# A change to a kernel

A Trainium2 kernel in raw Bass. Each change is traced through the code before it is run; then its result is given, and at the end why.

## The inputs

From the reference program:

~~~python
kernel_name = 'mk_adj_resnorm_d4_adj_r2_f84c0d'
~~~

The reference program's inputs, by name, type and shape:

~~~text
x: float32 [4096, 128]
adj: float32 [4096, 4096]
L0_gnn_w_global: float32 [1]
L0_gnn_w_local: float32 [4096]
L0_gnn_W_agg: float32 [128, 128]
L1_gnn_H_v: float32 [128, 1]
L2_gnn_W1: float32 [128, 16]
L2_gnn_W2: float32 [16, 128, 128]
L2_gnn_b: float32 [16, 128]
L3_gnn_W: float32 [128, 128]
L3_gnn_b: float32 [128]
~~~

## The kernel

This version passes the check below. Parts that the changes do not touch are left out, as marked.

~~~python
from contextlib import ExitStack
import concourse.bass as bass
from concourse import mybir
F32 = mybir.dt.float32
F32R = mybir.dt.float32r
BF16 = mybir.dt.bfloat16
ALU = mybir.AluOpType
ACT = mybir.ActivationFunctionType
P = 128
N = 4096
D = 128
TILES = N // P
GT = 4
GN = GT * P
GROUPS = N // GN
SLOT = 2048
RING = 8
PN = 2 * P
CHUNKS = RING
K = 16
EPS = 1e-5
BIG = 2.0 ** 80
def build(nc, x, adj_rows, adj_cols, w_global, w_local, w_agg, h_v, w1, w2, b2, w3t, b3, out):
    with ExitStack() as ctx:
        def sb(name, shape, dt=F32):
            return ctx.enter_context(nc.sbuf_tensor(name, shape, dt))
        def sem(name):
            return ctx.enter_context(nc.semaphore(name))
        KB = 1024
        arena = nc.sbuf_usable_end // 32 * 32 - 176 * KB
        def place(name, at_kb, shape, dt=F32):
            return nc.alloc_sbuf_tensor_at(name, shape, dt, offset=arena + at_kb * KB)
        XA = place("XA", 0, [P, TILES * D])
        XB = place("XB", 16, [P, TILES * D])
        SG = place("SG", 32, [P, TILES * D])
        h_hi = place("h_hi", 16, [P, TILES * D], F32R)
        h_lo = place("h_lo", 32, [P, TILES * D], F32R)
        ring = place("ring", 48, [P, RING, SLOT])
        eT = place("eT", 112, [P, 2, TILES, PN])
        a_hi = place("a_hi", 112, [P, 2, SLOT], F32R)
        a_lo = place("a_lo", 128, [P, 2, SLOT], F32R)
        w2_hi = place("w2_hi", 112, [D, K * D], F32R)
        w2_lo = place("w2_lo", 120, [D, K * D], F32R)
        terms = place("terms", 128, [P, K, D])
        s_hi = place("s_hi", 144, [P, TILES * D], F32R)
        s_lo = place("s_lo", 160, [P, TILES * D], F32R)
        w2_sb = sb("w2_sb", [P, K * D])
        penalty = w2_sb[:, :].bitcast(BF16)
        acc_sb = sb("acc_sb", [P, 4, GN])
        y = sb("y", [P, GT, D])
        xn = sb("xn", [P, GT, D])
        xT_sb = sb("xT_sb", [P, GN])
        tT_hi = sb("tT_hi", [P, P], F32R)
        tT_lo = sb("tT_lo", [P, P], F32R)
        ident = sb("ident", [P, P])
        wagg_sb = sb("wagg_sb", [D, D])
        w3t_sb = sb("w3t_sb", [D, D])
        w1_sb = sb("w1_sb", [D, K])
        w1_hi = sb("w1_hi", [D, K], F32R)
        w1_lo = sb("w1_lo", [D, K], F32R)
# ... lines 61 to 77 left out
        node_all = sb("node_all", [P, TILES * K])
        node_cur = sb("node_cur", [P, K])
        node4 = sb("node4", [P, GT * K])
        nodeT_sb = sb("nodeT_sb", [K, GN])
        acc = ctx.enter_context(nc.psum_tensor("acc", [P, 4, GN], F32))
        turn = ctx.enter_context(nc.psum_tensor("turn", [P, 2, GN], F32))
        nat = ctx.enter_context(nc.psum_tensor("nat", [P, GN], F32))
        xT = ctx.enter_context(nc.psum_tensor("xT", [P, GN], F32))
        nodeps = xT[:, 256:256 + K]
        landed = [sem(f"landed{i}") for i in range(RING)]
        x_landed = [sem(f"x_landed{i}") for i in range(CHUNKS)]
        small_landed = sem("small_landed")
        w2_landed = sem("w2_landed")
        stored = sem("stored")
        hi_done = sem("hi_done")
        lo_done = sem("lo_done")
        slot_used = sem("slot_used")
        x_hi_done = sem("x_hi_done")
        x_lo_done = sem("x_lo_done")
        ident_zero = sem("ident_zero")
# ... lines 98 to 103 left out
        acc_saved = sem("acc_saved")
        nat_done = sem("nat_done")
        nat_read = sem("nat_read")
# ... lines 107 to 133 left out
        p_xT = sem("p_xT")
        p_hi = sem("p_hi")
        p_lo = sem("p_lo")
        p_node = sem("p_node")
        p_node_saved = sem("p_node_saved")
        p_hw = sem("p_hw")
        p_hw_read = sem("p_hw_read")
        mix_done = sem("mix_done")
        mix_hi = sem("mix_hi")
        mix_lo = sem("mix_lo")
        node4_done = sem("node4_done")
        nodeT_done = sem("nodeT_done")
        nodeT_saved = sem("nodeT_saved")
        CUT2, CUT3 = 64, 96
        USED2, USED2B, USED3 = 64, 96, 128
        def cols(buf, start, width):
            return buf[:, start:start + width] if isinstance(start, int) else buf[:, bass.ds(start, width)]
        def tile(buf, t):
            return cols(buf, t * D, D)
        def group(buf, g):
            return cols(buf, g * GN, GN)
        def bank_of(b):
            return acc[:, b, :] if isinstance(b, int) else acc[:, bass.ds(b, 1), :].rearrange("p o n -> p (o n)")
# ... lines 157 to 160 left out
        def _(sp):
            def load(c, src, n, after=None, value=None):
                if after is not None:
                    sp.wait_ge(after, value)
                sp.dma_start(ring[:, c, :].rearrange("p (a n) -> p a n", a=src.shape[1]), src).then_inc(landed[c], 16)
            def columns(g, c):
                if isinstance(g, int):
                    return adj_cols[g:g + 1, :, c * SLOT:(c + 1) * SLOT].rearrange("o p n -> p o n")
                return adj_cols[bass.ds(g, 1), :, c * SLOT:(c + 1) * SLOT].rearrange("o p n -> p o n")
            def wide(t):
                part = slice(t * GN, (t + 1) * GN) if isinstance(t, int) else bass.ds(t * GN, GN)
                return adj_cols[0:4, :, part].rearrange("g p n -> p g n")
            def rows(t, half):
                return adj_rows[bass.ds(t, 1), :, half * SLOT:(half + 1) * SLOT].rearrange("o p n -> p o n")
            for c in range(CHUNKS):
                sp.dma_start(group(XA, c), group(x, c)).then_inc(x_landed[c], 16)
                load(c, columns(0, c), 0)
            with sp.Fori(1, GROUPS) as g:
                for c in range(CHUNKS):
                    load(c, columns(g, c), g, lo_done, g * RING + (c + 1 - RING))
            for c in range(CHUNKS):
                load(c, rows(c // 2, c % 2), GROUPS, lo_done, GROUPS * RING + (c + 1 - RING))
            with sp.Fori(1, GROUPS) as g:
                for c in range(CHUNKS):
                    load(c, rows(g * GT + c // 2, c % 2), g + GROUPS, turned, (g - 1) * (GT * CHUNKS) + 4 * (c + 1))
# ... lines 186 to 188 left out
                load(c, wide(c), 16, turned, (GROUPS - 1) * (GT * CHUNKS) + 4 * (c + 1))
            with sp.Fori(1, 4) as m:
                for c in range(CHUNKS):
                    load(c, wide(m * CHUNKS + c), m + 16, slot_used, (m - 1) * RING + (USED2 + c + 1))
            for c in range(CHUNKS):
                load(c, columns(4, c), 20, slot_used, 3 * RING + (USED2 + c + 1))
            with sp.Fori(5, GROUPS) as g:
                for c in range(CHUNKS):
                    load(c, columns(g, c), g + 16, lo_done, (g - 5) * RING + (CUT2 + c + 1))
            with sp.Fori(0, 4) as m:
                for c in range(CHUNKS):
                    load(c, wide(m * CHUNKS + c), m + 24, lo_done, m * RING + (CUT3 - RING + c + 1))
            with sp.Fori(4, GROUPS) as g:
                for c in range(CHUNKS):
                    load(c, columns(g, c), g + 24, lo_done, g * RING + (CUT3 - RING + c + 1))
            with sp.Fori(0, GROUPS) as g:
                sp.wait_ge(x_done, g + (3 * GROUPS + 1))
                sp.dma_start(out[bass.ds(g, 1), :, :, :].rearrange("o t p d -> p (o t) d"),
# ... lines 207 to 209 left out
        def _(pool):
            pool.memset(ident[:, :], 0.0).then_inc(ident_zero, 1)
            pool.memset(minus_half[:, :], -0.5).then_inc(consts, 1)
            pool.memset(ones_row[:, :], 1.0).then_inc(consts, 1)
            pool.wait_ge(ident_zero, 1)
            pool.affine_select(out=ident[:, :], in_=ident[:, :], compare_op=ALU.not_equal, fill=1.0, base=0,
                               pattern=[[-1, P]], channel_multiplier=1).then_inc(consts, 1)
            pool.wait_ge(consts, 3)
            with pool.Fori(0, 4 * GROUPS) as e:
                pool.wait_ge(var_done, e + 1)
                pool.tensor_tensor(rstd[:, :], var4[:, :], minus_half[:, :], ALU.pow).then_inc(rstd_done, 1)
        @block.scalar
        def _(act):
            for dst, src in ((wagg_sb[:, :], w_agg), (gate[:, 0:TILES], w_local), (gate[:, TILES:TILES + 1], w_global),
                             (hv_sb[:, :], h_v), (w1_sb[:, :], w1), (b2_sb[:, :], b2), (w3t_sb[:, :], w3t),
                             (b3_sb[:, :], b3)):
                act.dma_start(dst, src).then_inc(small_landed, 16)
            def high(c, rounds, free, b):
                act.wait_ge(landed[c], rounds * 16)
                if free is not None:
                    act.wait_ge(slot_used, free)
                act.activation(a_hi[:, b, :], ring[:, c, :], ACT.Copy).then_inc(hi_done, 1)
            def save_acc(complete, value, bank, k=0, turned_back=None):
                act.wait_ge(complete, value)
                if turned_back is not None:
                    act.wait_ge(nat_done, turned_back)
                act.activation(acc_sb[:, k, :], bank, ACT.Copy).then_inc(acc_saved, 1)
# ... lines 237 to 244 left out
            def save_scores(g):
                act.wait_ge(small_done, g + 1)
                act.activation(group(SG, g), turn[:, 0, :], ACT.Copy, scale=1.0 / BIG).then_inc(small_saved, 1)
            for c in range(CHUNKS):
                act.wait_ge(x_landed[c], 16)
                act.activation(group(s_hi, c), group(XA, c), ACT.Copy).then_inc(x_hi_done, 1)
                high(c, 1, c - 1 if c >= 2 else None, c % 2)
            act.wait_ge(small_landed, 16 * 8)
            act.activation(gate[:, :], gate[:, :], ACT.Exp, scale=-1.0).then_inc(gate_exp, 1)
            act.activation(w1_hi[:, :], w1_sb[:, :], ACT.Copy).then_inc(w1_hi_done, 1)
            def layer0(g):
                first = isinstance(g, int)
                for c in range(CHUNKS):
                    high(c, g + 1, g * RING + (c - 1), c % 2)
                    if c == 1:
                        save_acc(slot_used, g * RING, bank_of(0 if first else (g - 1) % 4),
                                 turned_back=None if first else g - 1)
                        if not first:
                            save_scores(g - 2)
                    if c == 6:
                        keep_xn(g - 1, group(XB, g - 1))
                    if c == 7:
                        save_xT(g - 1, first=first)
            layer0(1)
            with act.Fori(2, GROUPS) as g:
                layer0(g)
            last = GROUPS - 1
            save_acc(slot_used, GROUPS * RING, bank_of(last % 4), turned_back=last)
            save_scores(last - 1)
            save_xT(last)
            save_scores(last)
# ... lines 276 to 301 left out
            act.wait_ge(w2_landed, 16)
            act.wait_ge(weighed, 2 * GROUPS - 1)
            act.activation(w2_hi[:, :], w2_sb[:, :], ACT.Copy).then_inc(w2_hi_done, 1)
            def tile_high(t):
                act.wait_ge(p_xT, t + 1)
                if not (isinstance(t, int) and t == 0):
                    act.wait_ge(p_hw, t * 4)
                act.activation(tT_hi[:, :], xT[:, 0:P], ACT.Copy).then_inc(p_hi, 1)
            def mixture_high(t):
                act.wait_ge(mix_done, t + 1)
                act.activation(tile(s_hi, t), tile(SG, t), ACT.Copy).then_inc(mix_hi, 1)
            tile_high(0)
            save_acc(weighed, 2 * GROUPS, acc[:, 3, :], turned_back=2 * GROUPS - 1)
            with act.Fori(1, TILES) as t:
                tile_high(t)
                mixture_high(t - 1)
            mixture_high(TILES - 1)
            def node_in(g, first=False):
                if not first:
                    act.wait_ge(nodeT_done, g)
                act.activation(node4[:, :], cols(node_all, g * (GT * K), GT * K), ACT.Copy).then_inc(node4_done, 1)
            def node_turned(g):
                act.wait_ge(nodeT_done, g + 1)
                act.wait_ge(nat_done, g + 2 * GROUPS)
                act.activation(nodeT_sb[:, :], xT[0:K, :], ACT.Copy).then_inc(nodeT_saved, 1)
            def h_high(g):
                act.wait_ge(small_done, g + (GROUPS + 1))
                act.activation(group(h_hi, g), turn[:, 0, :], ACT.Copy).then_inc(small_saved, 1)
            def layer2(g):
                first = isinstance(g, int)
                for c in range(CHUNKS):
                    free = None if first and c < 2 else (g - 4) * RING + (USED2B + c - 1)
                    high(c, g + 17, free, c % 2)
                    if c == 0:
                        node_in(g - 4, first=first)
                    if c == 1:
                        save_acc(slot_used, USED2B, bank_of(g - 4), turned_back=g - 4 + 2 * GROUPS)
                        node_turned(g - 4)
                        if not first:
                            h_high(g - 5)
                    if c == 6:
                        keep_xn(g - 4 + 2 * GROUPS, group(XA, g - 4))
                    if c == 7:
                        save_xT(g - 4 + GROUPS)
# ... lines 346 to 348 left out
                layer2(g)
            act.wait_ge(nat_done, 2 * GROUPS + 4)
            for k in range(3):
                save_acc(slot_used, USED2B + (k + 1) * RING, acc[:, k, :], k)
            for t in range(2 * RING):
                high(t % RING, 25 + t // RING, USED3 + t - 1, t % 2)
                k = 4 + t // 4
                if t == 1:
                    save_acc(slot_used, USED3, acc[:, 3, :], 3)
                if t % 4 == 0:
                    h_high(k - 1)
                    node_in(k)
# ... lines 361 to 365 left out
            h_high(7)
            with act.Fori(2, 4) as m:
                for c in range(CHUNKS):
                    high(c, m + 25, m * RING + (USED3 + c - 1), c % 2)
            with act.Fori(4, GROUPS - 1) as g:
                for c in range(CHUNKS):
                    high(c, g + 25, g * RING + (USED3 + c - 1), c % 2)
                    if c in (1, 4):
                        e = (g - 4) * 2 + c // 4
                        save_acc(slot_used, g * RING + USED3, bank_of(e % 4), c // 4, turned_back=e + (3 * GROUPS - 1))
            for c in range(CHUNKS):
                high(c, GROUPS - 1 + 25, (GROUPS - 1) * RING + (USED3 + c - 1), c % 2)
                if c == 1:
                    save_acc(slot_used, USED3 + 7 * RING, acc[:, 2, :], 2)
            save_acc(slot_used, USED3 + 8 * RING, acc[:, 3, :], 3)
        @block.tensor
        def _(pe):
            pe.wait_ge(consts, 3)
            def three(dst, x_hi, x_lo, m_hi, m_lo, start, stop):
                pe.matmul(dst, x_hi, m_hi, start=start, stop=False)
                pe.matmul(dst, x_hi, m_lo, start=False, stop=False)
                return pe.matmul(dst, x_lo, m_hi, start=False, stop=stop)
            def group_chunk(cut, c, hi, lo, bank):
                pe.wait_ge(lo_done, cut)
                for a in range(4):
                    t = 4 * c + a
                    mm = three(bank, tile(hi, t), tile(lo, t), a_hi[:, c % 2, a * GN:(a + 1) * GN],
                               a_lo[:, c % 2, a * GN:(a + 1) * GN], t == 0, t == TILES - 1)
                mm.then_inc(slot_used, 1)
            def turn_back(e, k, weight, extra=False):
                pe.wait_ge(acc_saved, e + 1)
                if not (isinstance(e, int) and e == 0):
                    pe.wait_ge(nat_read, e)
                for q in range(GT):
                    mm = pe.matmul(nat[:, q * D:(q + 1) * D], acc_sb[:, k, q * P:(q + 1) * P], weight[:, :],
                                   start=True, stop=not extra)
                    if extra:
                        mm = pe.matmul(nat[:, q * D:(q + 1) * D], nodeT_sb[:, q * P:(q + 1) * P], b2_sb[:, :],
                                       start=False, stop=True)
                mm.then_inc(nat_done, 1)
# ... lines 406 to 414 left out
                pe.matmul(turn[:, 0, :], hv_wide[:, :], xT_sb[:, :], start=True, stop=True).then_inc(small_done, 1)
            for c in range(CHUNKS):
                pe.wait_ge(x_lo_done, c + 1)
                group_chunk(c + 1, c, s_hi, s_lo, acc[:, 0, :])
            pe.wait_ge(small_landed, 16 * 8)
            pe.wait_ge(hv_ready, 1)
            def layer0(g, four_ago=True):
                if four_ago:
                    pe.wait_ge(acc_saved, g - 3)
                for c in range(CHUNKS):
                    group_chunk(g * RING + (c + 1), c, s_hi, s_lo, bank_of(g % 4))
                    if c == 1:
                        turn_back(g - 1, 0, wagg_sb)
                    if c == 6:
                        turn_x(g - 1)
                    if c == 7:
                        scores(g - 1)
# ... lines 432 to 474 left out
            def turn_tile(t):
                if t >= TILES - GT:
                    pe.wait_ge(x_done, 2 * GROUPS)
                elif t == 0:
                    pe.wait_ge(x_done, 2 * GROUPS - 2)
                elif t == TILES - 2 * GT:
                    pe.wait_ge(x_done, 2 * GROUPS - 1)
                if t >= 1:
                    pe.wait_ge(p_lo, t)
                pe.transpose(xT[:, 0:P], tile(XA, t), ident[:, :]).then_inc(p_xT, 1)
            def node(t):
                pe.wait_ge(p_lo, t + 1)
                if t >= 1:
                    pe.wait_ge(p_node_saved, t)
                three(nodeps, tT_hi[:, :], tT_lo[:, :], w1_hi[:, :], w1_lo[:, :], True, True).then_inc(p_node, 1)
            def bases(t, c):
                n = 4 * t + c
                if n >= 2:
                    pe.wait_ge(p_hw_read, n - 1)
                part = slice(c * GN, (c + 1) * GN)
                three(turn[:, c % 2, :], tT_hi[:, :], tT_lo[:, :], w2_hi[:, part], w2_lo[:, part],
                      True, True).then_inc(p_hw, 1)
            turn_tile(0)
            weigh(GROUPS - 1, 1, range(TILES), acc[:, 3, :])
            pe.wait_ge(w1_cut, 1)
            pe.wait_ge(w2_cut, 1)
            for t in range(2):
                if t:
                    turn_tile(t)
                node(t)
                for c in range(4):
                    bases(t, c)
            turn_back(2 * GROUPS - 1, 0, ident)
            pe.wait_ge(acc_saved, 2 * GROUPS)
            for t in range(TILES):
                if t + 2 < TILES:
                    turn_tile(t + 2)
                pe.wait_ge(landed[t % RING], 16 * (2 * GROUPS + t // RING + 1))
                pe.wait_ge(mix_done, t + 1)
                for k in range(4):
                    mm = pe.matmul(acc[:, k, :], tile(SG, t), ring[:, t % RING, k * GN:(k + 1) * GN],
                                   start=(t == 0), stop=(t == TILES - 1))
                    if k == 3:
                        mm.then_inc(slot_used, 1)
                    if t + 2 < TILES:
                        if k == 0:
                            node(t + 2)
# ... lines 522 to 539 left out
            def layer2(g):
                for c in range(CHUNKS):
                    if c == 0:
                        turn_node(g - 4)
                        pe.wait_ge(acc_saved, g + (2 * GROUPS - 3))
                    group_chunk((g - 4) * RING + (CUT2 + c + 1), c, s_hi, s_lo, bank_of(g - 4))
                    if c == 1:
                        pe.wait_ge(nodeT_saved, g - 3)
                        turn_back(g + (2 * GROUPS - 4), 0, ident, extra=True)
                    if c == 6:
                        turn_x(g + (2 * GROUPS - 4))
                    if c == 7:
                        project(g - 4)
# ... lines 553 to 557 left out
            for t in range(TILES):
# ... lines 559 to 568 left out
                        turn_x(k + 2 * GROUPS)
                if t % 4 == 0:
                    pe.wait_ge(h_lo_done, t // GT + 1)
                pe.wait_ge(lo_done, CUT3 + t + 1)
                for a, (st, mv_) in enumerate(((h_hi, a_hi), (h_hi, a_lo), (h_lo, a_hi))):
                    for b in range(4):
                        mm = pe.matmul(acc[:, b, :], tile(st, t), mv_[:, t % 2, b * GN:(b + 1) * GN],
                                       start=(t == 0 and a == 0), stop=(t == TILES - 1 and a == 2))
                mm.then_inc(slot_used, 1)
            with pe.Fori(4, GROUPS - 1) as g:
                for c in range(CHUNKS):
                    if c == 0:
                        pe.wait_ge(acc_saved, (g - 4) * 2 + (3 * GROUPS + 1))
                    group_chunk(g * RING + (CUT3 + c + 1), c, h_hi, h_lo, bank_of(g - 4))
                    if c in (2, 5):
                        turn_back((g - 4) * 2 + (3 * GROUPS + c // 4), c // 4, ident)
            for c in range(CHUNKS):
                group_chunk((GROUPS - 1) * RING + (CUT3 + c + 1), c, h_hi, h_lo, acc[:, 3, :])
                if c == 2:
                    turn_back(3 * GROUPS + 6, 2, ident)
            turn_back(3 * GROUPS + 7, 3, ident)
        @block.vector
        def _(dve):
            flat_y = y[:, :, :].rearrange("p t d -> p (t d)")
            def low(c, cut, b):
                dve.wait_ge(hi_done, cut)
                dve.tensor_tensor(a_lo[:, b, :], ring[:, c, :], a_hi[:, b, :].bitcast(F32),
                                  ALU.subtract).then_inc(lo_done, 1)
            def norm_stats(e):
                for q in range(GT):
                    bn = dve.bn_stats(stats[:, q, :], y[:, q, :])
# ... lines 600 to 618 left out
            for c in range(CHUNKS):
                dve.wait_ge(x_hi_done, c + 1)
                dve.tensor_tensor(group(s_lo, c), group(XA, c), group(s_hi, c).bitcast(F32),
                                  ALU.subtract).then_inc(x_lo_done, 1)
                low(c, c + 1, c % 2)
            dve.wait_ge(small_landed, 16 * 8)
            dve.tensor_copy(hv_wide[:, :], hv_sb[:, 0:1].to_broadcast([D, P])).then_inc(hv_ready, 1)
            dve.wait_ge(w1_hi_done, 1)
# ... lines 627 to 651 left out
            def layer0(g):
                first = isinstance(g, int)
                for c in range(CHUNKS):
                    low(c, g * RING + (c + 1), c % 2)
                    if c == 2:
                        residual0(g - 1)
                    if c == 3:
                        stats0(g - 1)
                    if c == 4:
                        norm_var(g - 1)
                    if c == 5:
                        if not first:
                            dve.wait_ge(xn_kept, g - 1)
                        norm_out(g - 1, in_xn)
# ... lines 666 to 733 left out
            inverse(GROUPS - 1)
            dve.wait_ge(w2_hi_done, 1)
            dve.tensor_tensor(w2_lo[:, :], w2_sb[:, :], w2_hi[:, :].bitcast(F32), ALU.subtract).then_inc(w2_cut, 1)
            def tile_low(t):
                dve.wait_ge(p_hi, t + 1)
                dve.tensor_tensor(tT_lo[:, :], xT[:, 0:P], tT_hi[:, :].bitcast(F32), ALU.subtract).then_inc(p_lo, 1)
            def mixture(t):
                dve.wait_ge(p_node, t + 1)
                dve.tensor_copy(node_cur[:, :], nodeps)
                dve.tensor_copy(cols(node_all, t * K, K), nodeps).then_inc(p_node_saved, 1)
                dve.wait_ge(p_node_saved, t + 1)
                for c in range(4):
                    dve.wait_ge(p_hw, t * 4 + (c + 1))
                    dve.tensor_tensor(terms[:, 4 * c:4 * c + 4, :],
                                      turn[:, c % 2, :].rearrange("p (k f) -> p k f", k=4),
                                      node_cur[:, 4 * c:4 * c + 4].rearrange("p (k o) -> p k o", o=1).to_broadcast([P, 4, D]),
                                      ALU.mult).then_inc(p_hw_read, 1)
                dve.wait_ge(p_hw_read, t * 4 + 4)
                dve.tensor_reduce(tile(SG, t), terms[:, :, :].rearrange("p k f -> p f k"),
                                  mybir.AxisListType.X, ALU.add).then_inc(mix_done, 1)
            def mixture_low(t):
                dve.wait_ge(mix_hi, t + 1)
                dve.tensor_tensor(tile(s_lo, t), tile(SG, t), tile(s_hi, t).bitcast(F32),
                                  ALU.subtract).then_inc(mix_lo, 1)
            tile_low(0)
            mixture(0)
            tile_low(1)
            mixture(1)
            mixture_low(0)
            finish1(GROUPS - 1)
            with dve.Fori(2, TILES) as t:
                tile_low(t)
                mixture(t)
                mixture_low(t - 1)
            mixture_low(TILES - 1)
            def residual2(g):
                e = g + 2 * GROUPS
# ... lines 771 to 774 left out
            def h_low(g):
                dve.wait_ge(small_saved, g + (GROUPS + 1))
                dve.tensor_tensor(group(h_lo, g), turn[:, 0, :], group(h_hi, g).bitcast(F32),
                                  ALU.subtract).then_inc(h_lo_done, 1)
# ... lines 779 to 782 left out
            def layer2(g):
                first = isinstance(g, int)
                for c in range(CHUNKS):
                    low(c, (g - 4) * RING + (CUT2 + c + 1), c % 2)
                    if c == 1 and not first:
                        h_low(g - 5)
                    if c == 2:
                        residual2(g - 4)
                    if c == 3:
                        dve.wait_ge(nat_read, g + (2 * GROUPS - 3))
                        norm_stats(g + (2 * GROUPS - 4))
                    if c == 4:
                        norm_var(g + (2 * GROUPS - 4))
                    if c == 5:
                        out2(g - 4)
            layer2(4)
            with dve.Fori(5, GROUPS) as g:
                layer2(g)
            for t in range(2 * RING):
                low(t % RING, CUT3 + t + 1, t % 2)
                k = 4 + t // 4
                if t % 4 == 0:
                    h_low(k - 1)
# ... lines 806 to 812 left out
            h_low(7)
            with dve.Fori(2, 4) as m:
                for c in range(CHUNKS):
                    low(c, m * RING + (CUT3 + c + 1), c % 2)
            def residual3(g):
                e = g + 3 * GROUPS
                dve.wait_ge(x_done, e)
# ... lines 820 to 824 left out
            dve.wait_ge(xn_kept, 2 * GROUPS)
            def layer3(g, epilogues):
                for c in range(CHUNKS):
                    low(c, g * RING + (CUT3 + c + 1), c % 2)
                    if c >= 2 and (c - 2) // 3 < len(epilogues):
                        e = epilogues[(c - 2) // 3]
                        if c in (2, 5):
# ... lines 832 to 844 left out
_OUT = (GROUPS, GT, P, D)
def kernel(**inputs):
# ... lines 847 to 867 left out
    for name, value in laid.items():
        value = np.ascontiguousarray(value)
        arrays[f"in_{name}"] = value
        args.append(nc.dram_tensor(f"in_{name}", value.shape, mybir.dt.from_np(value.dtype), kind="ExternalInput").ap())
    args.append(nc.dram_tensor("out", _OUT, F32, kind="ExternalOutput").ap())
# ... lines 873 to 876 left out
~~~

## The check

Each version is built for the chip and then run in the instruction-level simulator with its race detector on. The run must end, and the outputs must be finite and agree with the reference within bounds. A version can fail by a data race, a semaphore race, a deadlock, NaN or inf, wrong values, a read of memory that it has not written, or a refusal by the build. The simulator fills memory that was never written with NaN and refuses most reads of bytes that still belong to an earlier tile.

## Change 1, to the kernel above

~~~diff
--- before.py
+++ after.py
@@ -16,6 +16,8 @@
 SLOT = 2048
 RING = 8
 PN = 2 * P
+CUT = SLOT // 2
+ROUND = 2 * RING
 CHUNKS = RING
 K = 16
 EPS = 1e-5
@@ -37,8 +39,8 @@
         h_lo = place("h_lo", 32, [P, TILES * D], F32R)
         ring = place("ring", 48, [P, RING, SLOT])
         eT = place("eT", 112, [P, 2, TILES, PN])
-        a_hi = place("a_hi", 112, [P, 2, SLOT], F32R)
-        a_lo = place("a_lo", 128, [P, 2, SLOT], F32R)
+        a_hi = place("a_hi", 112, [P, 4, CUT], F32R)
+        a_lo = place("a_lo", 128, [P, 4, CUT], F32R)
         w2_hi = place("w2_hi", 112, [D, K * D], F32R)
         w2_lo = place("w2_lo", 120, [D, K * D], F32R)
         terms = place("terms", 128, [P, K, D])
@@ -50,8 +52,8 @@
         y = sb("y", [P, GT, D])
         xn = sb("xn", [P, GT, D])
         xT_sb = sb("xT_sb", [P, GN])
-        tT_hi = sb("tT_hi", [P, P], F32R)
-        tT_lo = sb("tT_lo", [P, P], F32R)
+        tT_hi = sb("tT_hi", [P, 2, P], F32R)
+        tT_lo = sb("tT_lo", [P, 2, P], F32R)
         ident = sb("ident", [P, P])
         wagg_sb = sb("wagg_sb", [D, D])
         w3t_sb = sb("w3t_sb", [D, D])
@@ -91,7 +93,7 @@
         stored = sem("stored")
         hi_done = sem("hi_done")
         lo_done = sem("lo_done")
-        slot_used = sem("slot_used")
+        used = sem("used")
         x_hi_done = sem("x_hi_done")
         x_lo_done = sem("x_lo_done")
         ident_zero = sem("ident_zero")
@@ -144,8 +146,11 @@
         node4_done = sem("node4_done")
         nodeT_done = sem("nodeT_done")
         nodeT_saved = sem("nodeT_saved")
-        CUT2, CUT3 = 64, 96
-        USED2, USED2B, USED3 = 64, 96, 128
+        CUT2 = GROUPS * ROUND
+        CUT3 = CUT2 + 4 * ROUND
+        USED2 = CUT2
+        USED2B = USED2 + TILES
+        USED3 = USED2B + 4 * ROUND
         def cols(buf, start, width):
             return buf[:, start:start + width] if isinstance(start, int) else buf[:, bass.ds(start, width)]
         def tile(buf, t):
@@ -177,9 +182,9 @@
                 load(c, columns(0, c), 0)
             with sp.Fori(1, GROUPS) as g:
                 for c in range(CHUNKS):
-                    load(c, columns(g, c), g, lo_done, g * RING + (c + 1 - RING))
+                    load(c, columns(g, c), g, lo_done, g * ROUND + (2 * (c + 1) - ROUND))
             for c in range(CHUNKS):
-                load(c, rows(c // 2, c % 2), GROUPS, lo_done, GROUPS * RING + (c + 1 - RING))
+                load(c, rows(c // 2, c % 2), GROUPS, lo_done, (GROUPS - 1) * ROUND + 2 * (c + 1))
             with sp.Fori(1, GROUPS) as g:
                 for c in range(CHUNKS):
                     load(c, rows(g * GT + c // 2, c % 2), g + GROUPS, turned, (g - 1) * (GT * CHUNKS) + 4 * (c + 1))
@@ -189,18 +194,18 @@
                 load(c, wide(c), 16, turned, (GROUPS - 1) * (GT * CHUNKS) + 4 * (c + 1))
             with sp.Fori(1, 4) as m:
                 for c in range(CHUNKS):
-                    load(c, wide(m * CHUNKS + c), m + 16, slot_used, (m - 1) * RING + (USED2 + c + 1))
+                    load(c, wide(m * CHUNKS + c), m + 16, used, (m - 1) * RING + (USED2 + c + 1))
             for c in range(CHUNKS):
-                load(c, columns(4, c), 20, slot_used, 3 * RING + (USED2 + c + 1))
+                load(c, columns(4, c), 20, used, 3 * RING + (USED2 + c + 1))
             with sp.Fori(5, GROUPS) as g:
                 for c in range(CHUNKS):
-                    load(c, columns(g, c), g + 16, lo_done, (g - 5) * RING + (CUT2 + c + 1))
+                    load(c, columns(g, c), g + 16, lo_done, (g - 5) * ROUND + (CUT2 + 2 * (c + 1)))
             with sp.Fori(0, 4) as m:
                 for c in range(CHUNKS):
-                    load(c, wide(m * CHUNKS + c), m + 24, lo_done, m * RING + (CUT3 - RING + c + 1))
+                    load(c, wide(m * CHUNKS + c), m + 24, lo_done, m * ROUND + (CUT3 - ROUND + 2 * (c + 1)))
             with sp.Fori(4, GROUPS) as g:
                 for c in range(CHUNKS):
-                    load(c, columns(g, c), g + 24, lo_done, g * RING + (CUT3 - RING + c + 1))
+                    load(c, columns(g, c), g + 24, lo_done, g * ROUND + (CUT3 - ROUND + 2 * (c + 1)))
             with sp.Fori(0, GROUPS) as g:
                 sp.wait_ge(x_done, g + (3 * GROUPS + 1))
                 sp.dma_start(out[bass.ds(g, 1), :, :, :].rearrange("o t p d -> p (o t) d"),
@@ -224,11 +229,13 @@
                              (hv_sb[:, :], h_v), (w1_sb[:, :], w1), (b2_sb[:, :], b2), (w3t_sb[:, :], w3t),
                              (b3_sb[:, :], b3)):
                 act.dma_start(dst, src).then_inc(small_landed, 16)
-            def high(c, rounds, free, b):
+            def high(c, rounds, before):
                 act.wait_ge(landed[c], rounds * 16)
-                if free is not None:
-                    act.wait_ge(slot_used, free)
-                act.activation(a_hi[:, b, :], ring[:, c, :], ACT.Copy).then_inc(hi_done, 1)
+                for h in range(2):
+                    if before is not None and not (isinstance(before, int) and before + h < 4):
+                        act.wait_ge(used, before + (h - 3))
+                    act.activation(a_hi[:, (2 * c + h) % 4, :], ring[:, c, h * CUT:(h + 1) * CUT],
+                                   ACT.Copy).then_inc(hi_done, 1)
             def save_acc(complete, value, bank, k=0, turned_back=None):
                 act.wait_ge(complete, value)
                 if turned_back is not None:
@@ -248,16 +255,16 @@
             for c in range(CHUNKS):
                 act.wait_ge(x_landed[c], 16)
                 act.activation(group(s_hi, c), group(XA, c), ACT.Copy).then_inc(x_hi_done, 1)
-                high(c, 1, c - 1 if c >= 2 else None, c % 2)
+                high(c, 1, 2 * c)
             act.wait_ge(small_landed, 16 * 8)
             act.activation(gate[:, :], gate[:, :], ACT.Exp, scale=-1.0).then_inc(gate_exp, 1)
             act.activation(w1_hi[:, :], w1_sb[:, :], ACT.Copy).then_inc(w1_hi_done, 1)
             def layer0(g):
                 first = isinstance(g, int)
                 for c in range(CHUNKS):
-                    high(c, g + 1, g * RING + (c - 1), c % 2)
+                    high(c, g + 1, g * ROUND + 2 * c)
                     if c == 1:
-                        save_acc(slot_used, g * RING, bank_of(0 if first else (g - 1) % 4),
+                        save_acc(used, g * ROUND, bank_of(0 if first else (g - 1) % 4),
                                  turned_back=None if first else g - 1)
                         if not first:
                             save_scores(g - 2)
@@ -269,7 +276,7 @@
             with act.Fori(2, GROUPS) as g:
                 layer0(g)
             last = GROUPS - 1
-            save_acc(slot_used, GROUPS * RING, bank_of(last % 4), turned_back=last)
+            save_acc(used, GROUPS * ROUND, bank_of(last % 4), turned_back=last)
             save_scores(last - 1)
             save_xT(last)
             save_scores(last)
@@ -302,19 +309,22 @@
             act.wait_ge(w2_landed, 16)
             act.wait_ge(weighed, 2 * GROUPS - 1)
             act.activation(w2_hi[:, :], w2_sb[:, :], ACT.Copy).then_inc(w2_hi_done, 1)
-            def tile_high(t):
+            def tile_high(t, b):
                 act.wait_ge(p_xT, t + 1)
-                if not (isinstance(t, int) and t == 0):
-                    act.wait_ge(p_hw, t * 4)
-                act.activation(tT_hi[:, :], xT[:, 0:P], ACT.Copy).then_inc(p_hi, 1)
+                if not (isinstance(t, int) and t < 2):
+                    act.wait_ge(p_hw, t * 4 - 4)
+                act.activation(tT_hi[:, b, :], xT[:, b * P:(b + 1) * P], ACT.Copy).then_inc(p_hi, 1)
             def mixture_high(t):
                 act.wait_ge(mix_done, t + 1)
                 act.activation(tile(s_hi, t), tile(SG, t), ACT.Copy).then_inc(mix_hi, 1)
-            tile_high(0)
+            tile_high(0, 0)
+            tile_high(1, 1)
             save_acc(weighed, 2 * GROUPS, acc[:, 3, :], turned_back=2 * GROUPS - 1)
-            with act.Fori(1, TILES) as t:
-                tile_high(t)
-                mixture_high(t - 1)
+            with act.Fori(1, TILES // 2) as u:
+                for b in range(2):
+                    tile_high(u * 2 + b, b)
+                    mixture_high(u * 2 + (b - 2))
+            mixture_high(TILES - 2)
             mixture_high(TILES - 1)
             def node_in(g, first=False):
                 if not first:
@@ -330,12 +340,11 @@
             def layer2(g):
                 first = isinstance(g, int)
                 for c in range(CHUNKS):
-                    free = None if first and c < 2 else (g - 4) * RING + (USED2B + c - 1)
-                    high(c, g + 17, free, c % 2)
+                    high(c, g + 17, None if first and c < 2 else (g - 4) * ROUND + (USED2B + 2 * c))
                     if c == 0:
                         node_in(g - 4, first=first)
                     if c == 1:
-                        save_acc(slot_used, USED2B, bank_of(g - 4), turned_back=g - 4 + 2 * GROUPS)
+                        save_acc(used, USED2B, bank_of(g - 4), turned_back=g - 4 + 2 * GROUPS)
                         node_turned(g - 4)
                         if not first:
                             h_high(g - 5)
@@ -349,12 +358,12 @@
                 layer2(g)
             act.wait_ge(nat_done, 2 * GROUPS + 4)
             for k in range(3):
-                save_acc(slot_used, USED2B + (k + 1) * RING, acc[:, k, :], k)
+                save_acc(used, USED2B + (k + 1) * ROUND, acc[:, k, :], k)
             for t in range(2 * RING):
-                high(t % RING, 25 + t // RING, USED3 + t - 1, t % 2)
+                high(t % RING, 25 + t // RING, USED3 + 2 * t)
                 k = 4 + t // 4
                 if t == 1:
-                    save_acc(slot_used, USED3, acc[:, 3, :], 3)
+                    save_acc(used, USED3, acc[:, 3, :], 3)
                 if t % 4 == 0:
                     h_high(k - 1)
                     node_in(k)
@@ -366,18 +375,18 @@
             h_high(7)
             with act.Fori(2, 4) as m:
                 for c in range(CHUNKS):
-                    high(c, m + 25, m * RING + (USED3 + c - 1), c % 2)
+                    high(c, m + 25, m * ROUND + (USED3 + 2 * c))
             with act.Fori(4, GROUPS - 1) as g:
                 for c in range(CHUNKS):
-                    high(c, g + 25, g * RING + (USED3 + c - 1), c % 2)
+                    high(c, g + 25, g * ROUND + (USED3 + 2 * c))
                     if c in (1, 4):
                         e = (g - 4) * 2 + c // 4
-                        save_acc(slot_used, g * RING + USED3, bank_of(e % 4), c // 4, turned_back=e + (3 * GROUPS - 1))
+                        save_acc(used, g * ROUND + USED3, bank_of(e % 4), c // 4, turned_back=e + (3 * GROUPS - 1))
             for c in range(CHUNKS):
-                high(c, GROUPS - 1 + 25, (GROUPS - 1) * RING + (USED3 + c - 1), c % 2)
+                high(c, GROUPS - 1 + 25, (GROUPS - 1) * ROUND + (USED3 + 2 * c))
                 if c == 1:
-                    save_acc(slot_used, USED3 + 7 * RING, acc[:, 2, :], 2)
-            save_acc(slot_used, USED3 + 8 * RING, acc[:, 3, :], 3)
+                    save_acc(used, USED3 + 7 * ROUND, acc[:, 2, :], 2)
+            save_acc(used, USED3 + 8 * ROUND, acc[:, 3, :], 3)
         @block.tensor
         def _(pe):
             pe.wait_ge(consts, 3)
@@ -386,12 +395,14 @@
                 pe.matmul(dst, x_hi, m_lo, start=False, stop=False)
                 return pe.matmul(dst, x_lo, m_hi, start=False, stop=stop)
             def group_chunk(cut, c, hi, lo, bank):
-                pe.wait_ge(lo_done, cut)
-                for a in range(4):
-                    t = 4 * c + a
-                    mm = three(bank, tile(hi, t), tile(lo, t), a_hi[:, c % 2, a * GN:(a + 1) * GN],
-                               a_lo[:, c % 2, a * GN:(a + 1) * GN], t == 0, t == TILES - 1)
-                mm.then_inc(slot_used, 1)
+                for h in range(2):
+                    pe.wait_ge(lo_done, cut + (h + 1))
+                    b = (2 * c + h) % 4
+                    for a in range(2):
+                        t = 4 * c + 2 * h + a
+                        mm = three(bank, tile(hi, t), tile(lo, t), a_hi[:, b, a * GN:(a + 1) * GN],
+                                   a_lo[:, b, a * GN:(a + 1) * GN], t == 0, t == TILES - 1)
+                    mm.then_inc(used, 1)
             def turn_back(e, k, weight, extra=False):
                 pe.wait_ge(acc_saved, e + 1)
                 if not (isinstance(e, int) and e == 0):
@@ -415,14 +426,14 @@
                 pe.matmul(turn[:, 0, :], hv_wide[:, :], xT_sb[:, :], start=True, stop=True).then_inc(small_done, 1)
             for c in range(CHUNKS):
                 pe.wait_ge(x_lo_done, c + 1)
-                group_chunk(c + 1, c, s_hi, s_lo, acc[:, 0, :])
+                group_chunk(2 * c, c, s_hi, s_lo, acc[:, 0, :])
             pe.wait_ge(small_landed, 16 * 8)
             pe.wait_ge(hv_ready, 1)
             def layer0(g, four_ago=True):
                 if four_ago:
                     pe.wait_ge(acc_saved, g - 3)
                 for c in range(CHUNKS):
-                    group_chunk(g * RING + (c + 1), c, s_hi, s_lo, bank_of(g % 4))
+                    group_chunk(g * ROUND + 2 * c, c, s_hi, s_lo, bank_of(g % 4))
                     if c == 1:
                         turn_back(g - 1, 0, wagg_sb)
                     if c == 6:
@@ -479,43 +490,43 @@
                     pe.wait_ge(x_done, 2 * GROUPS - 2)
                 elif t == TILES - 2 * GT:
                     pe.wait_ge(x_done, 2 * GROUPS - 1)
-                if t >= 1:
-                    pe.wait_ge(p_lo, t)
-                pe.transpose(xT[:, 0:P], tile(XA, t), ident[:, :]).then_inc(p_xT, 1)
+                if t >= 2:
+                    pe.wait_ge(p_lo, t - 1)
+                pe.transpose(xT[:, t % 2 * P:(t % 2 + 1) * P], tile(XA, t), ident[:, :]).then_inc(p_xT, 1)
             def node(t):
                 pe.wait_ge(p_lo, t + 1)
                 if t >= 1:
                     pe.wait_ge(p_node_saved, t)
-                three(nodeps, tT_hi[:, :], tT_lo[:, :], w1_hi[:, :], w1_lo[:, :], True, True).then_inc(p_node, 1)
+                three(nodeps, tT_hi[:, t % 2, :], tT_lo[:, t % 2, :], w1_hi[:, :], w1_lo[:, :], True, True).then_inc(p_node, 1)
             def bases(t, c):
                 n = 4 * t + c
                 if n >= 2:
                     pe.wait_ge(p_hw_read, n - 1)
                 part = slice(c * GN, (c + 1) * GN)
-                three(turn[:, c % 2, :], tT_hi[:, :], tT_lo[:, :], w2_hi[:, part], w2_lo[:, part],
+                three(turn[:, c % 2, :], tT_hi[:, t % 2, :], tT_lo[:, t % 2, :], w2_hi[:, part], w2_lo[:, part],
                       True, True).then_inc(p_hw, 1)
             turn_tile(0)
+            turn_tile(1)
             weigh(GROUPS - 1, 1, range(TILES), acc[:, 3, :])
             pe.wait_ge(w1_cut, 1)
             pe.wait_ge(w2_cut, 1)
             for t in range(2):
-                if t:
-                    turn_tile(t)
                 node(t)
                 for c in range(4):
                     bases(t, c)
             turn_back(2 * GROUPS - 1, 0, ident)
             pe.wait_ge(acc_saved, 2 * GROUPS)
+            turn_tile(2)
             for t in range(TILES):
-                if t + 2 < TILES:
-                    turn_tile(t + 2)
+                if t + 3 < TILES:
+                    turn_tile(t + 3)
                 pe.wait_ge(landed[t % RING], 16 * (2 * GROUPS + t // RING + 1))
                 pe.wait_ge(mix_done, t + 1)
                 for k in range(4):
                     mm = pe.matmul(acc[:, k, :], tile(SG, t), ring[:, t % RING, k * GN:(k + 1) * GN],
                                    start=(t == 0), stop=(t == TILES - 1))
                     if k == 3:
-                        mm.then_inc(slot_used, 1)
+                        mm.then_inc(used, 1)
                     if t + 2 < TILES:
                         if k == 0:
                             node(t + 2)
@@ -542,7 +553,7 @@
                     if c == 0:
                         turn_node(g - 4)
                         pe.wait_ge(acc_saved, g + (2 * GROUPS - 3))
-                    group_chunk((g - 4) * RING + (CUT2 + c + 1), c, s_hi, s_lo, bank_of(g - 4))
+                    group_chunk((g - 4) * ROUND + (CUT2 + 2 * c), c, s_hi, s_lo, bank_of(g - 4))
                     if c == 1:
                         pe.wait_ge(nodeT_saved, g - 3)
                         turn_back(g + (2 * GROUPS - 4), 0, ident, extra=True)
@@ -569,31 +580,35 @@
                         turn_x(k + 2 * GROUPS)
                 if t % 4 == 0:
                     pe.wait_ge(h_lo_done, t // GT + 1)
-                pe.wait_ge(lo_done, CUT3 + t + 1)
-                for a, (st, mv_) in enumerate(((h_hi, a_hi), (h_hi, a_lo), (h_lo, a_hi))):
-                    for b in range(4):
-                        mm = pe.matmul(acc[:, b, :], tile(st, t), mv_[:, t % 2, b * GN:(b + 1) * GN],
-                                       start=(t == 0 and a == 0), stop=(t == TILES - 1 and a == 2))
-                mm.then_inc(slot_used, 1)
+                for h in range(2):
+                    pe.wait_ge(lo_done, CUT3 + 2 * t + h + 1)
+                    for a, (still, moving) in enumerate(((h_hi, a_hi), (h_hi, a_lo), (h_lo, a_hi))):
+                        for b in range(2):
+                            mm = pe.matmul(acc[:, 2 * h + b, :], tile(still, t),
+                                           moving[:, (2 * t + h) % 4, b * GN:(b + 1) * GN],
+                                           start=(t == 0 and a == 0), stop=(t == TILES - 1 and a == 2))
+                    mm.then_inc(used, 1)
             with pe.Fori(4, GROUPS - 1) as g:
                 for c in range(CHUNKS):
                     if c == 0:
                         pe.wait_ge(acc_saved, (g - 4) * 2 + (3 * GROUPS + 1))
-                    group_chunk(g * RING + (CUT3 + c + 1), c, h_hi, h_lo, bank_of(g - 4))
+                    group_chunk(g * ROUND + (CUT3 + 2 * c), c, h_hi, h_lo, bank_of(g - 4))
                     if c in (2, 5):
                         turn_back((g - 4) * 2 + (3 * GROUPS + c // 4), c // 4, ident)
             for c in range(CHUNKS):
-                group_chunk((GROUPS - 1) * RING + (CUT3 + c + 1), c, h_hi, h_lo, acc[:, 3, :])
+                group_chunk((GROUPS - 1) * ROUND + (CUT3 + 2 * c), c, h_hi, h_lo, acc[:, 3, :])
                 if c == 2:
                     turn_back(3 * GROUPS + 6, 2, ident)
             turn_back(3 * GROUPS + 7, 3, ident)
         @block.vector
         def _(dve):
             flat_y = y[:, :, :].rearrange("p t d -> p (t d)")
-            def low(c, cut, b):
-                dve.wait_ge(hi_done, cut)
-                dve.tensor_tensor(a_lo[:, b, :], ring[:, c, :], a_hi[:, b, :].bitcast(F32),
-                                  ALU.subtract).then_inc(lo_done, 1)
+            def low(c, cut):
+                for h in range(2):
+                    b = (2 * c + h) % 4
+                    dve.wait_ge(hi_done, cut + (h + 1))
+                    dve.tensor_tensor(a_lo[:, b, :], ring[:, c, h * CUT:(h + 1) * CUT], a_hi[:, b, :].bitcast(F32),
+                                      ALU.subtract).then_inc(lo_done, 1)
             def norm_stats(e):
                 for q in range(GT):
                     bn = dve.bn_stats(stats[:, q, :], y[:, q, :])
@@ -620,7 +635,7 @@
                 dve.wait_ge(x_hi_done, c + 1)
                 dve.tensor_tensor(group(s_lo, c), group(XA, c), group(s_hi, c).bitcast(F32),
                                   ALU.subtract).then_inc(x_lo_done, 1)
-                low(c, c + 1, c % 2)
+                low(c, 2 * c)
             dve.wait_ge(small_landed, 16 * 8)
             dve.tensor_copy(hv_wide[:, :], hv_sb[:, 0:1].to_broadcast([D, P])).then_inc(hv_ready, 1)
             dve.wait_ge(w1_hi_done, 1)
@@ -652,7 +667,7 @@
             def layer0(g):
                 first = isinstance(g, int)
                 for c in range(CHUNKS):
-                    low(c, g * RING + (c + 1), c % 2)
+                    low(c, g * ROUND + 2 * c)
                     if c == 2:
                         residual0(g - 1)
                     if c == 3:
@@ -734,10 +749,13 @@
             inverse(GROUPS - 1)
             dve.wait_ge(w2_hi_done, 1)
             dve.tensor_tensor(w2_lo[:, :], w2_sb[:, :], w2_hi[:, :].bitcast(F32), ALU.subtract).then_inc(w2_cut, 1)
-            def tile_low(t):
+            def tile_low(t, b):
                 dve.wait_ge(p_hi, t + 1)
-                dve.tensor_tensor(tT_lo[:, :], xT[:, 0:P], tT_hi[:, :].bitcast(F32), ALU.subtract).then_inc(p_lo, 1)
-            def mixture(t):
+                dve.tensor_tensor(tT_lo[:, b, :], xT[:, b * P:(b + 1) * P], tT_hi[:, b, :].bitcast(F32),
+                                  ALU.subtract).then_inc(p_lo, 1)
+            def mixture_terms(t):
+                if not (isinstance(t, int) and t == 0):
+                    dve.wait_ge(mix_done, t)
                 dve.wait_ge(p_node, t + 1)
                 dve.tensor_copy(node_cur[:, :], nodeps)
                 dve.tensor_copy(cols(node_all, t * K, K), nodeps).then_inc(p_node_saved, 1)
@@ -748,6 +766,7 @@
                                       turn[:, c % 2, :].rearrange("p (k f) -> p k f", k=4),
                                       node_cur[:, 4 * c:4 * c + 4].rearrange("p (k o) -> p k o", o=1).to_broadcast([P, 4, D]),
                                       ALU.mult).then_inc(p_hw_read, 1)
+            def mixture_sum(t):
                 dve.wait_ge(p_hw_read, t * 4 + 4)
                 dve.tensor_reduce(tile(SG, t), terms[:, :, :].rearrange("p k f -> p f k"),
                                   mybir.AxisListType.X, ALU.add).then_inc(mix_done, 1)
@@ -755,16 +774,27 @@
                 dve.wait_ge(mix_hi, t + 1)
                 dve.tensor_tensor(tile(s_lo, t), tile(SG, t), tile(s_hi, t).bitcast(F32),
                                   ALU.subtract).then_inc(mix_lo, 1)
-            tile_low(0)
-            mixture(0)
-            tile_low(1)
-            mixture(1)
-            mixture_low(0)
+            tile_low(0, 0)
+            for t in range(2):
+                mixture_terms(t)
+                if t == 0:
+                    tile_low(1, 1)
+                mixture_sum(t)
             finish1(GROUPS - 1)
-            with dve.Fori(2, TILES) as t:
-                tile_low(t)
-                mixture(t)
-                mixture_low(t - 1)
+            tile_low(2, 0)
+            with dve.Fori(1, TILES // 2 - 1) as u:
+                for b in range(2):
+                    mixture_terms(u * 2 + b)
+                    tile_low(u * 2 + (b + 1), (b + 1) % 2)
+                    mixture_sum(u * 2 + b)
+                    mixture_low(u * 2 + (b - 2))
+            for t in (TILES - 2, TILES - 1):
+                mixture_terms(t)
+                if t == TILES - 2:
+                    tile_low(TILES - 1, 1)
+                mixture_sum(t)
+                mixture_low(t - 2)
+            mixture_low(TILES - 2)
             mixture_low(TILES - 1)
             def residual2(g):
                 e = g + 2 * GROUPS
@@ -783,7 +813,7 @@
             def layer2(g):
                 first = isinstance(g, int)
                 for c in range(CHUNKS):
-                    low(c, (g - 4) * RING + (CUT2 + c + 1), c % 2)
+                    low(c, (g - 4) * ROUND + (CUT2 + 2 * c))
                     if c == 1 and not first:
                         h_low(g - 5)
                     if c == 2:
@@ -799,7 +829,7 @@
             with dve.Fori(5, GROUPS) as g:
                 layer2(g)
             for t in range(2 * RING):
-                low(t % RING, CUT3 + t + 1, t % 2)
+                low(t % RING, CUT3 + 2 * t)
                 k = 4 + t // 4
                 if t % 4 == 0:
                     h_low(k - 1)
@@ -813,7 +843,7 @@
             h_low(7)
             with dve.Fori(2, 4) as m:
                 for c in range(CHUNKS):
-                    low(c, m * RING + (CUT3 + c + 1), c % 2)
+                    low(c, m * ROUND + (CUT3 + 2 * c))
             def residual3(g):
                 e = g + 3 * GROUPS
                 dve.wait_ge(x_done, e)
@@ -825,7 +855,7 @@
             dve.wait_ge(xn_kept, 2 * GROUPS)
             def layer3(g, epilogues):
                 for c in range(CHUNKS):
-                    low(c, g * RING + (CUT3 + c + 1), c % 2)
+                    low(c, g * ROUND + (CUT3 + 2 * c))
                     if c >= 2 and (c - 2) // 3 < len(epilogues):
                         e = epilogues[(c - 2) // 3]
                         if c in (2, 5):
~~~

### Trace

1. The diff, hunk by hunk.
- Constants: `CUT` = 1024, `ROUND` = 16.
- `a_hi`, `a_lo` become [P, 4, 1024]; still 16 KiB each at 112 and 128.
- `tT_hi`, `tT_lo` get two slots.
- `slot_used` is renamed `used`.
- CUT2 = 128, CUT3 = 192, USED2 = 128, USED2B = 160, USED3 = 224.
- SP loads: `lo_done` thresholds doubled; mixture-phase `used` waits keep `RING`.
- ACT `high`: two half copies, waits `used >= before + h - 3`.
- ACT call sites of `high` and `save_acc`: rescaled.
- ACT `tile_high(t, b)`: reads `xT[:, b*P:(b+1)*P]`, waits `p_hw >= 4t - 4`; loop unrolled by two.
- PE `group_chunk`: per half, `lo_done` wait and `used` increment.
- PE `turn_tile`: writes half `t % 2` of `xT`, waits `p_lo >= t - 1`, issued one tile earlier; `node` and `bases` read slot `t % 2`.
- PE last layer: per half, banks `2h + b` of `acc`.
- DVE `low`: two halves. `tile_low(t, b)`; `mixture` split into terms and sum; order changed.

2. Rename. Does a left-out line still name `slot_used`? The lines of `weigh`, `finish1`, `keep_xn`, `save_xT` and the `bases` calls of the main loop are left out, so nothing here rests on them. Every printed use is renamed.

3. Counts. Layer 0 gives 8 × 8 × 2 = 128 on `hi_done`, `lo_done`, `used`: CUT2 = USED2 = 128. The mixture loop adds 32 to `used` only: 160. Layer 2 adds 4 × 16 = 64: `lo_done` 192, `used` 224. All five constants agree.

4. Four-slot ring in layer 0. Half n = 16g + 2c + h goes to slot n % 4 (16 is a multiple of 4). ACT waits `used >= n - 3`, meaning half n − 4 is consumed: n = 4 waits 1, n = 70 waits 67, n = 127 waits 124; n < 4 is skipped by `before + h < 4`. DVE `low` waits `hi_done >= n + 1`, so its write to `a_lo` follows the same release. PE waits `lo_done >= n + 1`. The increment sits on the last matmul of the half, and the Trainium skill, "TensorE: Matmul & The Clock Gate", states that matmuls finish in program order, so it covers all six. `t = 4c + 2h + a` with columns `a*GN` in half h matches ring columns (2h + a) × 512. Closed.

5. SP reuse of ring slot c. g = 1, c = 0 waits `lo_done >= 2`, both halves of chunk 0; g = 7, c = 7 waits 112. The `rows` loads wait 114..128. Layer 2: g = 5, c = 0 waits 130. Wide loads: m = 0, c = 0 waits 178, that is 128 + 48 + 2, chunk 0 of group 7. Last: g = 7, c = 7 waits 304, chunk 7 of round 6 (192 + 96 + 16). Each names the second half of the slot's previous tenant.

6. Layer 2 and 3 on ACT. Layer 2, g = 4, c = 2, h = 0 waits `used >= 161`, its half 0. For c < 2 `before` is None, covering four halves, the same 16 KiB the two old slots covered. Layer 3, t = 0, h = 0 waits 221: layer 2's half 60 in slot 0. In the wide pass half h writes banks 2h, 2h + 1, each with `start` at t = 0, a = 0. `save_acc(used, USED3, acc[:, 3, :], 3)` at t = 1 needs 224, the end of layer 2. These thresholds hold.

7. Same-byte reuse of `xT` halves. `turn_tile(t)` overwrites half t % 2, last read by `tile_high(t - 2)` and `tile_low(t - 2)`. `p_lo >= t - 1` means `tile_low(t - 2)` finished, and it waited `p_hi >= t - 1`. `tT_hi[:, b, :]` is rewritten after `p_hw >= 4t - 4`, all `bases(t - 2)`, with `node(t - 2)` earlier on PE. At byte level this closes.

8. The bank. `xT` is [P, 512] fp32, 2 KiB per partition: one PSUM bank. Half 0 is columns 0..127, half 1 is 128..255, `nodeps` 256..271, all on 128 partitions. The Trainium skill, "PSUM — Partial Sum Buffer", states that two engines on one bank and quadrant at once collide, even at disjoint columns and even read against read, and that the guard must go by bank. Is each new pair ordered?

9. First trips. PE runs `turn_tile(0)`, then `turn_tile(1)`. For t = 1 no `x_done` branch applies (1 is not 0, not 24, below 28) and `if t >= 2` skips the `p_lo` wait, which before was `p_lo >= 1`. ACT `tile_high(0, 0)` waits only `p_xT >= 1` and reads columns 0..127, released by the completion of transpose 0, while transpose 1 writes columns 128..255 of the same bank directly behind it. No semaphore orders that read against that write. Next, `tile_high(1, 1)` on ACT (after `p_xT >= 2`) and `tile_low(0, 0)` on DVE (after `p_hi >= 1`) read the bank with nothing between them.

10. Middle trip, t = 10. PE issues `turn_tile(13)`, waiting `p_lo >= 12`, which is `tile_low(11)` done. `tile_low(12, 0)` follows `mixture_terms(11)` on DVE and reads half 0; the wait for it, `p_lo >= 13` in `node(12)`, comes after the transpose. `tile_high(12)` likewise is unordered with it. In the old code `turn_tile(t)` waited `p_lo >= t` and DVE ran `tile_low(t - 1)`; that excluded these readers. At the end, `turn_tile(31)` at t = 28 waits `p_lo >= 30` while `tile_low(30)` may read. The unordered bank pair recurs on every trip.

11. A point against: in the earlier version the copies of `nodeps` in `mixture(t)` follow `tile_low(t)`, so `turn_tile(t + 1)` looks unordered with them. For t ≥ 2 it follows `bases(t, c)`, which wait `p_hw_read`; for c ≥ 2 that needs terms of tile t, after the `nodeps` copies. For t = 0, `bases(0, 2)` waits `p_hw_read >= 1` before `turn_tile(1)`. So the earlier version kept the bank exclusive, provided the unseen `bases` calls follow that shape; the printed t = 0 case does. The change loses this.

12. Deadlock? PE: `node(0)` needs `tile_low(0)`, which needs `tile_high(0)`; available. `turn_tile(2)` needs `p_lo >= 1`. `turn_tile(3)` needs `p_lo >= 2`, from `tile_low(1, 1)`. `node(2)` needs `tile_low(2, 0)`, needing `tile_high(2)` (`p_hw >= 4`, `p_xT >= 3`, after `save_acc`). `tile_high(3)` needs `p_hw >= 8`, met by the prologue. `tile_low(3)` follows `mixture_terms(2)`, fed by trip t = 0. ACT `tile_high(4)` needs `p_xT >= 5` from trip 1, which needs `p_lo >= 3`. No cycle appears.

13. DVE `terms` and `node_cur`: `mixture_terms(t)` waits `mix_done >= t`, so the previous reduce has read `terms`. `mixture_low(t - 2)` waits `mix_hi >= t - 1`; all 32 tiles are covered (0..27 in the loop, then 28..31). SBUF growth is 1 KiB; operands keep their dtypes and memories.

14. Weighing. The ring split is consistent throughout. The one fault found is the double buffering of `xT` inside a single PSUM bank: the first unordered pair is `tile_high(0, 0)` reading while `turn_tile(1)` writes, absent from the semaphore chain on every schedule, and repeated on each trip. No NaN, deadlock or build refusal precedes it in the printed lines. The forecast is a data race in the form of a PSUM bank conflict; a pass would need the detector to judge by bytes only.

Verdict before the run: it fails with a data race (chance of passing: 14 in 100).

### Result

The version failed with a data race.

~~~text
PsumBankConflict: PSUM bank conflict (core 0): Activation READ(xT) and the earlier PE WRITE(xT) both use PSUM bank 7, partitions 0-31, and nothing orders them: the earlier instruction is PE instruction #2374 and engine Activation is only synchronized with PE instructions through #2373.
Prior Instruction I-3058 :  PE Matmult out=[dt.float32@xT_set+128:[[512, 128], [1, 128]]] in=[dt.float32@ident_set:[[128, 128], [1, 128]], dt.float32@XA_49_set+128:[[4096, 128], [1, 128]]] start_tensor_calc=True stop_tensor_calc=True is_transpose=True tile_size=(128, 128) tile_position=(0, 0)  update:S[p_xT]++1
Current Instruction I-1226 : ACT Activation wait:S[p_xT]>=1 out=[dt.float32r@tT_hi_set:[[256, 128], [1, 128]]] in=[dt.float32@xT_set:[[512, 128], [1, 128]], 0, 1, 0] func=ActivationFunctionType.Copy  update:S[p_hi]++1
~~~

## Trying a fix

Step 9 found it: PE #2374 is `turn_tile(1)` writing `xT_set+128`, bank 7, while `tile_high(0, 0)`, synchronized through #2373, reads `xT`. A repair can put each buffered tile, with its `nodeps`, in its own bank; `nat` can serve odd tiles, guarded by `nat_read`.

~~~diff
--- before.py
+++ after.py
@@ -86,5 +86,6 @@
         nat = ctx.enter_context(nc.psum_tensor("nat", [P, GN], F32))
         xT = ctx.enter_context(nc.psum_tensor("xT", [P, GN], F32))
-        nodeps = xT[:, 256:256 + K]
+        tile_ps = (xT[:, 0:P], nat[:, 0:P])
+        nodeps = (xT[:, 256:256 + K], nat[:, 256:256 + K])
         landed = [sem(f"landed{i}") for i in range(RING)]
         x_landed = [sem(f"x_landed{i}") for i in range(CHUNKS)]
@@ -314,5 +315,5 @@
                 if not (isinstance(t, int) and t < 2):
                     act.wait_ge(p_hw, t * 4 - 4)
-                act.activation(tT_hi[:, b, :], xT[:, b * P:(b + 1) * P], ACT.Copy).then_inc(p_hi, 1)
+                act.activation(tT_hi[:, b, :], tile_ps[b], ACT.Copy).then_inc(p_hi, 1)
             def mixture_high(t):
                 act.wait_ge(mix_done, t + 1)
@@ -492,11 +493,14 @@
                     pe.wait_ge(x_done, 2 * GROUPS - 1)
                 if t >= 2:
-                    pe.wait_ge(p_lo, t - 1)
-                pe.transpose(xT[:, t % 2 * P:(t % 2 + 1) * P], tile(XA, t), ident[:, :]).then_inc(p_xT, 1)
+                    pe.wait_ge(p_node_saved, t - 1)
+                if t in (1, 3):
+                    pe.wait_ge(nat_read, 2 * GROUPS - 1 + t // 2)
+                pe.transpose(tile_ps[t % 2], tile(XA, t), ident[:, :]).then_inc(p_xT, 1)
             def node(t):
                 pe.wait_ge(p_lo, t + 1)
                 if t >= 1:
                     pe.wait_ge(p_node_saved, t)
-                three(nodeps, tT_hi[:, t % 2, :], tT_lo[:, t % 2, :], w1_hi[:, :], w1_lo[:, :], True, True).then_inc(p_node, 1)
+                three(nodeps[t % 2], tT_hi[:, t % 2, :], tT_lo[:, t % 2, :], w1_hi[:, :], w1_lo[:, :],
+                      True, True).then_inc(p_node, 1)
             def bases(t, c):
                 n = 4 * t + c
@@ -507,8 +511,8 @@
                       True, True).then_inc(p_hw, 1)
             turn_tile(0)
-            turn_tile(1)
             weigh(GROUPS - 1, 1, range(TILES), acc[:, 3, :])
             pe.wait_ge(w1_cut, 1)
             pe.wait_ge(w2_cut, 1)
+            turn_tile(1)
             for t in range(2):
                 node(t)
@@ -752,12 +756,12 @@
             def tile_low(t, b):
                 dve.wait_ge(p_hi, t + 1)
-                dve.tensor_tensor(tT_lo[:, b, :], xT[:, b * P:(b + 1) * P], tT_hi[:, b, :].bitcast(F32),
+                dve.tensor_tensor(tT_lo[:, b, :], tile_ps[b], tT_hi[:, b, :].bitcast(F32),
                                   ALU.subtract).then_inc(p_lo, 1)
-            def mixture_terms(t):
+            def mixture_terms(t, b):
                 if not (isinstance(t, int) and t == 0):
                     dve.wait_ge(mix_done, t)
                 dve.wait_ge(p_node, t + 1)
-                dve.tensor_copy(node_cur[:, :], nodeps)
-                dve.tensor_copy(cols(node_all, t * K, K), nodeps).then_inc(p_node_saved, 1)
+                dve.tensor_copy(node_cur[:, :], nodeps[b])
+                dve.tensor_copy(cols(node_all, t * K, K), nodeps[b]).then_inc(p_node_saved, 1)
                 dve.wait_ge(p_node_saved, t + 1)
                 for c in range(4):
@@ -777,5 +781,5 @@
             tile_low(0, 0)
             for t in range(2):
-                mixture_terms(t)
+                mixture_terms(t, t % 2)
                 if t == 0:
                     tile_low(1, 1)
@@ -785,10 +789,10 @@
             with dve.Fori(1, TILES // 2 - 1) as u:
                 for b in range(2):
-                    mixture_terms(u * 2 + b)
+                    mixture_terms(u * 2 + b, b)
                     tile_low(u * 2 + (b + 1), (b + 1) % 2)
                     mixture_sum(u * 2 + b)
                     mixture_low(u * 2 + (b - 2))
             for t in (TILES - 2, TILES - 1):
-                mixture_terms(t)
+                mixture_terms(t, t % 2)
                 if t == TILES - 2:
                     tile_low(TILES - 1, 1)
~~~

Per bank, the order becomes transpose, `tile_high`, `tile_low`, `node`, `nodeps` copies, next transpose, closed by `p_node_saved`. `turn_back(2 * GROUPS - 1, 0, ident)` follows tile 1's readers through `bases(1, 3)`, and `turn_tile(3)` waits for 16 on `nat_read`. PSUM stays at eight banks. The risk is that left-out `finish1` likely, but not visibly, supplies those counts; a wrong one could deadlock or race, and a later fault may also be hidden. A pass remains likelier. Chance of passing: 80 in 100.

The patched version read memory that it had not written, or went out of bounds.

~~~text
RuntimeError: Attempt to read data for sbuf tensor XA_49 (id: 6) accessed memory that's potentially conflicting with
  - nodeT_sb (line 28, 
~~~

### A second try, on top of the first

The bank conflict is gone and a fault that it hid shows. The message, cut after `nodeT_sb (line 28,`, names bytes shared by `XA` and `nodeT_sb`. `XA` starts at `arena`, a fixed 176 KiB below the usable end, while the `sb` tensors are allocated apart from it. The change's second slots in `tT_hi` and `tT_lo` add 512 bytes each, likely pushing `nodeT_sb`, the last printed `sb` tensor, up to 1 KiB into `XA`. Then `node_turned` overwrites `XA` data, likely read by a layer 2 residual. Step 13 counted the growth but not the limit. A repair must return at least 1 KiB. In the mixture phase `terms` ends at 136 and `s_hi` starts at 144, so both split buffers, 1 KiB each, fit at 136 and 137.

~~~diff
--- before.py
+++ after.py
@@ -45,4 +45,6 @@
         w2_lo = place("w2_lo", 120, [D, K * D], F32R)
         terms = place("terms", 128, [P, K, D])
+        tT_hi = place("tT_hi", 136, [P, 2, P], F32R)
+        tT_lo = place("tT_lo", 137, [P, 2, P], F32R)
         s_hi = place("s_hi", 144, [P, TILES * D], F32R)
         s_lo = place("s_lo", 160, [P, TILES * D], F32R)
@@ -53,6 +55,4 @@
         xn = sb("xn", [P, GT, D])
         xT_sb = sb("xT_sb", [P, GN])
-        tT_hi = sb("tT_hi", [P, 2, P], F32R)
-        tT_lo = sb("tT_lo", [P, 2, P], F32R)
         ident = sb("ident", [P, P])
         wagg_sb = sb("wagg_sb", [D, D])
~~~

The `sb` tensors now take 1 KiB less than before the change, so `nodeT_sb` should clear `XA`. The new bytes lie in `eT` slot 0; `tile_high(0, 0)` follows the `weighed` wait for 15 that already frees that slot for `w2_hi`. Layer 2 rewrites them as `a_lo` slot 2 only after `mixture_terms` has waited for all `bases`. The risks are that the left-out `weigh` likely, but not visibly, matches this, and a later fault in layers 2 or 3. Chance of passing: 85 in 100.

The patched version passed the check.

The run confirms that both reported faults are gone and the outputs agree; the patched version was not run on a chip. The first is cured by separate banks and by waits that order each bank's reuse, the second by moving `tT_hi` and `tT_lo` out of the `sb` space. The message gives no size for the overlap, so the second try's "at least 1 KiB" is too strict: returning the added 1 KiB is enough, and less may be. It gives up the issue of `turn_tile(1)` ahead of `weigh`. That left-out `finish1` supplies the `nat_read` counts, and that left-out `weigh` has finished with `eT` slot 0 at count 15, stay guesses that the pass fits. The printed lines still have no check that the `sb` tensors end below `arena`.

## Why change 1 failed

The rule that decides the first fault is in the message and in the Trainium skill, "PSUM — Partial Sum Buffer", alike: two engines on one bank and quadrant collide even at disjoint columns. Before the change, `pe.wait_ge(p_lo, t)` held each transpose after the first until `tile_high` and `tile_low` had read the previous one. The second fault follows a rule of space: `arena` is counted back from the end of SBUF, so growth in the `sb` tensors does not move it, and an `sb` tensor that reaches past it shares bytes with `XA`. Only the place of `tT_hi` and `tT_lo` differs between the version that failed so and the one that passed; how far the `sb` tensors reach depends also on lines that are left out. A chip is exposed to the first fault too: by that page an overlap raises `PSUM_COLLISION` and colliding reads mostly return wrong data (not run).

The trace in hindsight. Step 9 decided the first fault, on the bank arithmetic of step 8, and named the reported pair. The result settles the closing doubt of step 14: for two engines in PSUM the detector judges by bank and quadrant, not by bytes. Step 11 holds for the printed `bases(0, c)` and `bases(1, c)`; its claim for later tiles rested on the left-out `bases` calls, as did part of step 12. Steps 10 and 14 overstate with "on every trip" and "on each trip": trips t = 29 to 31 issue no transpose, because of `if t + 3 < TILES`. The further pairs of steps 9 and 10 are not in the message; the patched version puts the two sides of each pair in separate banks, and `p_node_saved` orders the next transpose into a bank after that bank's readers. Step 13 counted the SBUF growth without asking whether `arena` left room for it, so step 14 counted one fault where the first try's run showed a second.

To carry over. When a change double-buffers a PSUM tensor by column halves or relaxes the wait before a PE write, work out whether the accesses share one 2 KiB bank and a 32-partition quadrant, and if so check that every two of them from different engines are still ordered, two reads included. When a change enlarges SBUF buffers, check their total against any region placed at a fixed address.
